# A change to a kernel

A Trainium2 kernel in raw Bass. Each change is traced through the code before it is run; then its result is given, and at the end why.

## The inputs

The reference program's inputs, by name, type and shape:

~~~text
L0_attn_x: float32 [16, 512, 128]
L0_attn_qkv_w: float32 [384, 128]
L0_attn_qkv_b: float32 [384]
L0_attn_proj_w: float32 [128, 128]
L0_attn_proj_b: float32 [128]
L0_ffn_router_w: float32 [160, 128]
L0_ffn_expert_bias: float32 [160]
L0_ffn_w_gate: float32 [160, 64, 128]
L0_ffn_w_down: float32 [160, 128, 64]
L0_ffn_w_gate_shared: float32 [64, 128]
L0_ffn_w_down_shared: float32 [128, 64]
L0_c: float32 [16, 128]
L0_wmod: float32 [128, 768]
~~~

## The kernel

This version passes the check below. Parts that the changes do not touch are left out, as marked.

~~~python
from contextlib import ExitStack
import concourse.bass as bass
import concourse.mybir as mybir
from concourse.alu_op_type import AluOpType as ALU
F32, BF16, I32, U32 = mybir.dt.float32, mybir.dt.bfloat16, mybir.dt.int32, mybir.dt.uint32
ACT = mybir.ActivationFunctionType
AX = mybir.AxisListType
P = 128
NB, S, D = 16, 512, 128
NT = S // P
H, HD = 16, 8
NE, TOPK, INTER = 160, 8, 64
GRP = 4
LATE = 14
SPAN = S * TOPK // P
NPAGE1 = NE + LATE * SPAN
NPAGE = 2 * NE + NB * SPAN
NGRP1, NGRP = NPAGE1 // GRP, NPAGE // GRP
PCOL1 = -(-LATE * SPAN // P)
PCOL = PCOL1 - (-(NB - LATE) * SPAN // P)
SLOTS = 8
MAXROW = 48
Q_RUNS = ((0, (0, 0, 0)), (3, (1, 1)), (5, (2,)))
K_RUNS = ((0, (0, 1, 2)), (3, (0, 1)), (5, (0,)))
EPS = 1e-5
SCALE = 1.0 / HD ** 0.5
NEG = -3.0e38
WROW = INTER + D
PACK = GRP * INTER + GRP * D // 2
TAKEN = float(2 ** 18)
TILES = 8
DEEP = 10
SLOT = 3
SWITCH = 28
PUTS = 64
class Events:
    def __init__(self, sem, names):
        self.sem, self.names, self.k = sem, names, 0
    def done(self, ins, name):
        assert self.names[self.k % len(self.names)] == name, (name, self.names[self.k % len(self.names)])
        self.k += 1
        ins.then_inc(self.sem, 1)
    def wait(self, eng, name, n):
        wait(eng, self.sem, n * len(self.names) + self.names.index(name) + 1)
def wait(eng, sem, value):
    if value > 0:
        eng.wait_ge(sem, value)
def merge(*streams):
    timed = []
    for order, (steps, start, end, *lag) in enumerate(streams):
        share = (end - start) / len(steps)
        for k, step in enumerate(steps):
            for j, (name, f) in enumerate(step.items()):
                at = start + share * (k + 0.5 + j * (lag[0] if lag else 0.9) / max(len(step) - 1, 1))
                timed.append((at, order, k, j, {name: f}))
    return [t[-1] for t in sorted(timed, key=lambda t: t[:4])]
def run(eng_name, eng, steps):
    for step in steps:
        if eng_name in step:
            step[eng_name](eng)
def build(nc, x, wts, brow, wexp, wpack, wds, const, constb, restb, out):
    with ExitStack() as ctx:
        def sb(name, shape, dt=F32):
            return ctx.enter_context(nc.sbuf_tensor(name, shape, dt))
        def sem(name):
            return ctx.enter_context(nc.semaphore(name))
        qd = nc.dram_tensor("q_stacks", (NB, 2, 64, 8 * S), BF16, kind="Internal").ap()
        kd = nc.dram_tensor("k_stacks", (NB, 2, 64, 8 * S), BF16, kind="Internal").ap()
        pages = nc.dram_tensor("pages", (NPAGE * P, D), F32, kind="Internal").ap()
        results = nc.dram_tensor("results", (NPAGE * P, D), F32, kind="Internal").ap()
        eb_d = nc.dram_tensor("eb_parts", (1, 3 * NE), BF16, kind="Internal").ap()
        ends_d = nc.dram_tensor("page_ends", (1, NB * NE), F32, kind="Internal").ap()
        table_d = nc.dram_tensor("page_table", (PCOL * P,), I32, kind="Internal").ap()
        nw = wts.shape[1]
        w_all = sb("w_all", [P, nw])
        col = {}
        at = 0
        for name, width in (("wq", D), ("wqr", D), ("wk", D), ("wkr", D), ("wv", D), ("wp", D), ("rw", NE),
                            ("wmod", 6 * D), ("cT", NB), ("wgs", INTER), ("bq", 1), ("bqr", 1), ("bk", 1),
                            ("bkr", 1), ("bp", 1), ("bv", 1)):
            col[name] = w_all[:, at:at + width]
            at += width
        assert at == nw
        eb_row = sb("eb_row", [1, NE])
        eb_part = sb("eb_part", [3, NE], BF16)
        wds_sb = sb("wds_sb", [P, D])
        c_all = sb("c_all", [P, const.shape[1]])
        cosT, sinT = c_all[:, 0:S], c_all[:, S:2 * S]
        ident = c_all[:, 2 * S:2 * S + P]
        iota_e = c_all[:, 2 * S + P:2 * S + P + NE]
        page_no = c_all[:, 2 * S + P + NE:2 * S + P + NE + PCOL]
        cb_all = sb("cb_all", [P, 10 * P], BF16)
        identb, upper, onesb, pick_lo, pick_hi, late = (cb_all[:, i * P:(i + 1) * P] for i in range(6))
        mask_w = cb_all[:, 6 * P:10 * P]
        shelf = sb("shelf", [P, 10, S], BF16)
        part = {"q": shelf[:, 0:3, :], "k": shelf[:, 3:6, :]}
        masked, rest_rows = shelf[:, 6:8, :], shelf[:, 8:10, :]
        work = sb("work", [P, 6, S])
        ones_row = sb("ones_row", [1, P])
        zero_row = sb("zero_row", [1, NE])
        mhalf = sb("mhalf", [P, NT])
        silu_c = sb("silu_c", [P, NB])
        sig_c = sb("sig_c", [P, NB])
        mod = sb("mod", [P, 6, NB])
        gsign = sb("gsign", [P, 2, NB])
        gabs = sb("gabs", [P, 2, NB])
        gneg = sb("gneg", [P, 2, NB])
        ga_bp = sb("ga_bp", [P, NB])
        bpv = sb("bpv", [P, 1])
        xr = sb("xr", [P, NB * NT, D])
        vh = sb("vh", [P, NB, S])
        qm = sb("qm", [P, 2, 2, S], BF16)
        km = sb("km", [P, 2, 2, S], BF16)
        qe = sb("qe", [P, 2, 2, S], BF16)
        ke = sb("ke", [P, 2, 2, S], BF16)
        prob = sb("prob", [P, 20, S])
        v_ext = sb("v_ext", [P, NT, H, 32])
        stat = sb("stat", [P, NT, 6])
# ... lines 119 to 121 left out
        xn = work[:, 0, :].rearrange("p (t d) -> p t d", d=D)
# ... lines 123 to 129 left out
        onorm = sb("onorm", [P, NT, D])
# ... lines 131 to 136 left out
        xn2 = sb("xn2", [P, NT, D])
        h2T = sb("h2T", [P, S])
        h2 = sb("h2", [P, NT, D])
        logit = sb("logit", [P, NT, NE])
        free_rows = sb("free_rows", [P, GRP, D])
        logit_cut = on_att[:, :, :].rearrange("p a t -> p (a t)")[:, 0:NT * NE].rearrange("p (t k) -> p t k", k=NE)
        chosen = sb("chosen", [P, NT, NE], BF16)
        v8 = sb("v8", [P, NT, TOPK])
        i8 = sb("i8", [P, NT, TOPK], U32)
        j8 = sb("j8", [P, NT, TOPK], U32)
        hit = sb("hit", [P, NT, TOPK, TOPK])
        pos8 = sb("pos8", [P, NT, TOPK])
        sg = sb("sg", [P, NT, TOPK])
        sg_sum = sb("sg_sum", [P, NT])
        pos_s = sb("pos_s", [P, NT * TOPK], U32)
        pos_all = sb("pos_all", [P, NB, NT * TOPK], U32)
        wts_all = sb("wts_all", [P, NB, NT * TOPK])
        step_p = sb("step_p", [P, 2, NE])
        place = xn2[:, :, :].rearrange("p t d -> p (t d)")[:, 0:2 * NE].rearrange("p (t k) -> p t k", k=NE)
        junk = on_att[:, :, :].rearrange("p a t -> p (a t)").bitcast(BF16)[:, 0:TOPK * NE] \
            .rearrange("p (k e) -> p k e", k=TOPK)
# ... lines 158 to 168 left out
        s_w, s_const, s_x, s_zero, s_set, s_zfill, s_rest = (
            sem(n) for n in ("s_w", "s_const", "s_x", "s_zero", "s_set", "s_zfill", "s_rest"))
        s_modd, s_modp, s_moda = sem("s_modd"), sem("s_modp"), sem("s_moda")
        s_eb, s_ebd = sem("s_eb"), sem("s_ebd")
        pre_d = Events(sem("pre_d"), ["stats", "aggr", "var", "xn", "q_a", "q_b", "q", "k_a", "k_b", "k"])
        pre_g = Events(sem("pre_g"), ["rstd", "q_rest", "q_3", "k_rest", "k_3"])
        pre_a = Events(sem("pre_a"), ["hT", "q_1", "q_2", "k_1", "v", "k_2"])
        pre_p = Events(sem("pre_p"), ["T", "q_a", "q_b", "k_a", "k_b", "v"])
        s_store = {"q": sem("s_store_q"), "k": sem("s_store_k")}
        s_mxp, s_mxd = sem("s_mxp"), sem("s_mxd")
        fin_d = Events(sem("fin_d"), ["m1", "rest", "m2", "m3"])
        s_finp, s_fina, s_mstore = sem("s_finp"), sem("s_fina"), sem("s_mstore")
        s_ldm = [sem(f"s_ldm{c}") for c in range(4)]
        s_lde = [sem(f"s_lde{c}") for c in range(4)]
        s_exp, s_exa = sem("s_exp"), sem("s_exa")
        s_pv, s_ov, s_ot, s_rd, s_on, s_vx = (sem(n) for n in ("s_pv", "s_ov", "s_ot", "s_rd", "s_on", "s_vx"))
        post_p = Events(sem("post_p"), ["onT", "proj", "attT", "h2T", "log0", "log1", "cnt", "bc", "z0", "z1", "h2"])
        post_a = Events(sem("post_a"), ["onT", "att", "h2T", "h2T_keep", "log0", "log1", "sig", "bc", "h2"])
        post_d = Events(sem("post_d"), ["x1", "stats", "aggr", "var", "xn", "v8", "i8", "cut", "chosen",
# ... lines 188 to 190 left out
                                        "pos_s", "pos_all", "wts", "same"])
        post_g = Events(sem("post_g"), ["rstd", "hit", "four", "two", "wts"])
        s_scat = sem("s_scat")
        s_ends = sem("s_ends")
        s_tab, s_tabd, s_pos = [sem("s_tab1"), sem("s_tab2")], [sem("s_tabd1"), sem("s_tabd2")], sem("s_pos")
        s_new = sem("s_new")
# ... lines 197 to 200 left out
        def plain_rows(e, n):
            for w, d in enumerate((qd, kd)):
                e.dma_start(d[bass.ds(n, 1), :, MAXROW:64].rearrange("o a r (g t) -> (r g) (o a) t", t=S),
                            rest_rows[:, w:w + 1, :].broadcast_to([P, 2, S])).then_inc(s_rest, 16)
        setup = [
            {"sp": lambda e: [
                e.dma_start(xr[:, 0:NT, :], x[0].rearrange("(t p) d -> p t d", p=P)).then_inc(s_x, 16),
                e.dma_start(w_all[:, :], wts).then_inc(s_w, 16),
# ... lines 209 to 230 left out
            {"act": lambda e: [e.wait_ge(s_w, 16),
                               e.activation(sig_c[:, :], col["cT"], ACT.Exp, scale=-1.0).then_inc(s_moda, 1)]},
            {"dve": lambda e: [e.wait_ge(s_moda, 1),
# ... lines 234 to 237 left out
                               e.tensor_tensor(silu_c[:, :], sig_c[:, :], col["cT"], ALU.mult).then_inc(s_modd, 1)]},
            {"pe": lambda e: [e.wait_ge(s_modd, 3),
                              [e.matmul(MB[:, j * NB:(j + 1) * NB], col["wmod"][:, j * D:(j + 1) * D], silu_c[:, :],
# ... lines 241 to 243 left out
            {"dve": lambda e: [
# ... lines 245 to 247 left out
                e.tensor_scalar(gsign[:, :, :], mod[:, 2::3, :], 0.0, 2.0, ALU.is_ge, ALU.mult).then_inc(s_modd, 1),
                e.tensor_scalar(gneg[:, :, :], mod[:, 2::3, :], -1.0, 0.25, ALU.mult, ALU.max).then_inc(s_modd, 1),
# ... lines 250 to 252 left out
                e.scalar_tensor_tensor(out=mod[:, 2::3, :], in0=gsign[:, :, :], scalar=-1.0, in1=gabs[:, :, :],
                                       op0=ALU.add, op1=ALU.mult).then_inc(s_modd, 1),
# ... lines 255 to 257 left out
                e.tensor_scalar(ga_bp[:, :], mod[:, 2, :], bpv[:, 0:1], None, ALU.mult).then_inc(s_modd, 1)]},
            {"dve": lambda e: [
                e.wait_ge(s_const, 80),
                e.tensor_scalar(rows[:, 0, 1, :], iota_e[0:1, :], float(P), float(P), ALU.mult, ALU.add).then_inc(s_set, 1),
# ... lines 262 to 275 left out
        def xtile(n, t):
            return xr[:, bass.ds(n * NT + t, 1), :].rearrange("p o d -> p (o d)")
        def seq(n):
            return xr[:, bass.ds(n * NT, NT), :]
        def mcol(j, n):
            return mod[:, j, bass.ds(n, 1)]
# ... lines 282 to 294 left out
        def clear(e, z):
            dst = pages[bass.ds(z * (ZG * GRP * P), ZG * GRP * P), :].rearrange("(b p r) c -> p b (r c)", b=ZG, p=P)
            src = free_rows[:, :, :].rearrange("p (o r) c -> p o (r c)", o=1).broadcast_to([P, ZG, GRP * D])
# ... lines 298 to 306 left out
        def pre(n):
            steps = []
            def ln(e):
                if n in X_DONE:
                    e.wait_ge(s_x, X_DONE[n])
                pre_p.wait(e, "T", n - 1)
# ... lines 313 to 327 left out
            def norm(e, half):
                if half == 0:
                    pre_g.wait(e, "rstd", n)
                    pre_p.wait(e, "T", n - 1)
                for t in (2 * half, 2 * half + 1):
                    last = e.tensor_scalar(xn[:, t, :], xtile(n, t), mv[:, t, 0:1], rstd[:, t:t + 1],
                                           ALU.subtract, ALU.mult)
                if half == 1:
                    pre_d.done(last, "xn")
            def tr(e):
# ... lines 338 to 345 left out
                pre_p.done(last, "T")
            def modulate(e):
                pre_p.wait(e, "T", n)
                if n == 0:
                    e.wait_ge(s_modd, MODDONE)
                pre_a.done(e.activation(hT[:, :], MA[:, :], ACT.Identity, bias=mcol(0, n), scale=mcol(1, n)), "hT")
# ... lines 352 to 354 left out
            for w, prev in (("q", None), ("k", "q")):
# ... lines 356 to 361 left out
                def rope_a(e, w=w):
# ... lines 363 to 365 left out
                    pre_d.done(e.scalar_tensor_tensor(out=rot_a[:, :], in0=MA[:, :], scalar=col["b" + w], in1=cosT,
                                                      op0=ALU.add, op1=ALU.mult), w + "_a")
# ... lines 368 to 370 left out
                def rope_b(e, w=w):
                    pre_p.wait(e, w + "_b", n)
                    pre_d.done(e.scalar_tensor_tensor(out=rot_b[:, :], in0=MA[:, :], scalar=col["b" + w + "r"],
                                                      in1=sinT, op0=ALU.add, op1=ALU.mult), w + "_b")
# ... lines 375 to 378 left out
                def part1(e, w=w):
                    pre_d.wait(e, w, n)
                    wait(e, s_store[w], 16 * 6 * n)
                    pre_a.done(e.activation(part[w][:, 0, :], full[:, :], ACT.Identity), w + "_1")
# ... lines 383 to 387 left out
                def part2(e, w=w):
                    pre_g.wait(e, w + "_rest", n)
                    pre_a.done(e.activation(part[w][:, 1, :], rest[:, :], ACT.Identity), w + "_2")
# ... lines 391 to 394 left out
                def store(e, w=w):
                    pre_g.wait(e, w + "_3", n)
                    stacks = (qd if w == "q" else kd)[bass.ds(n, 1)].rearrange("o a r (g t) -> (o a) r g t", t=S)
                    for first, parts in (Q_RUNS if w == "q" else K_RUNS):
                        m = len(parts)
                        for par in range(2):
                            dst = stacks[par, first * 8:(first + m) * 8].rearrange("(s r) g t -> (r g) s t", s=m)
                            src = part[w][par * 64:(par + 1) * 64, parts[0]:parts[0] + (1 if w == "q" else m), :]
                            e.dma_start(dst, src.broadcast_to([64, m, S]) if w == "q" and m > 1 else src) \
# ... lines 404 to 415 left out
            def v_keep(e):
                pre_p.wait(e, "v", n)
                pre_a.done(e.activation(vh[:, bass.ds(n, 1), :].rearrange("p o t -> p (o t)"), MA[:, :],
                                        ACT.Identity), "v")
# ... lines 420 to 439 left out
        def max_unit(n, g):
# ... lines 441 to 454 left out
            def reduce(e):
# ... lines 456 to 458 left out
                for h, i, c0 in pieces:
                    last = e.tensor_tensor_reduce(
                        out=masked[:, g % 2, c0:c0 + (i + 1) * P], in0=MX[g % 2][:, c0:c0 + (i + 1) * P],
                        in1=mask_w[:, S - (i + 1) * P:S], scale=1.0, scalar=NEG, op0=ALU.add, op1=ALU.max,
# ... lines 463 to 465 left out
        def max_end(n):
            def split(e):
# ... lines 468 to 470 left out
                fin_d.done(e.tensor_scalar(rmax_part[:, 0, :], flat, -1.0, None, ALU.mult), "m1")
                fin_d.wait(e, "m1", n)
                fin_d.done(e.scalar_tensor_tensor(out=rmax_rest[:, :], in0=flat, scalar=-1.0,
                                                  in1=rmax_part[:, 0, :], op0=ALU.mult, op1=ALU.subtract), "rest")
# ... lines 475 to 486 left out
            def keep(e):
                e.wait_ge(s_finp, n + 1)
                wait(e, s_mstore, 32 * n)
                e.activation(rmax_T[:, :], ma_b[0:64, 0:3 * P], ACT.Identity).then_inc(s_fina, 1)
            def store(e):
                wait(e, s_fina, n + 1)
                for par in range(2):
                    dst = qd[bass.ds(n, 1), par].rearrange("o r t -> (o r) t")[MAXROW:MAXROW + 3, :]
# ... lines 495 to 498 left out
        def stack(d, n, c):
            return d[bass.ds(n, 1)].rearrange("o a r t -> (o a r) t")[:, 2 * c * S:(2 * c + 2) * S]
# ... lines 501 to 511 left out
        def exp_unit(n, g):
# ... lines 513 to 525 left out
            def hide(e, pick, at):
# ... lines 527 to 531 left out
                if m == 2:
                    over = over.rearrange("p (m q) -> p m q", m=1).broadcast_to([P // 2, 2, P // 2])
# ... lines 534 to 541 left out
            def expo(e):
# ... lines 543 to 546 left out
                e.activation(prob[:, slot, :], ST[g % 3][:, :], ACT.Exp, scale=SCALE).then_inc(s_exa, 1)
# ... lines 548 to 558 left out
        def attend(q):
            n, c = divmod(q, 4)
            def vx(e):
# ... lines 562 to 565 left out
                e.activation(v_ext[:, :, 4 * c:4 * c + 4, 0:HD],
                             vh[:, bass.ds(n, 1), :].rearrange("p o (t h d) -> p (o t) h d", t=NT, d=HD)
                             [:, :, 4 * c:4 * c + 4, :], ACT.Identity).then_inc(s_vx, 1)
# ... lines 569 to 580 left out
            def take(e):
                e.wait_ge(s_pv, 4 * n + c + 1)
                wait(e, s_ot, 4 * n + c - 1)
                e.activation(oT[:, c % 2, :], PV[:, :], ACT.Identity).then_inc(s_ov, 1)
# ... lines 585 to 589 left out
            def norm(e):
# ... lines 591 to 597 left out
                e.tensor_tensor(onorm[:, :, 32 * c:32 * c + 32].rearrange("p t (g d) -> p t g d", g=4),
                                heads[:, :, :, 0:HD],
                                rden[:, :, :].rearrange("p t (g o) -> p t g o", o=1)
                                .broadcast_to([P, NT, 4, HD]), ALU.mult).then_inc(s_on, 1)
# ... lines 602 to 604 left out
        def core(i):
# ... lines 606 to 611 left out
            while todo_m or todo_e:
# ... lines 613 to 636 left out
        def scatter(e, n, t, k):
# ... lines 638 to 641 left out
            e.indirect_dma_start(
                out=pages, in_=h2[:, t, :], in_offset=None,
                out_offset=bass.IndirectOffsetOnAxis(ap=pos_s[:, t * TOPK + k:t * TOPK + k + 1], axis=0),
            ).then_inc(s_scat, 16)
        def ends_store(e, n):
            post_d.wait(e, "endp", n)
            e.dma_start(ends_d[:, bass.ds(n * NE, NE)], endp[:, n % 2, :]).then_inc(s_ends, 16)
        def over_rank(a):
            return a[:, :, :].rearrange("p t (k o) -> p t k o", o=1).broadcast_to([P, NT, TOPK, TOPK])
        def over_place(a):
            return a[:, :, :].rearrange("p t (o k) -> p t o k", o=1).broadcast_to([P, NT, TOPK, TOPK])
        def post(n):
            steps = []
            P_, A_, D_, G_ = post_p, post_a, post_d, post_g
# ... lines 656 to 661 left out
            def on_keep(e):
                P_.wait(e, "onT", n)
                D_.wait(e, "at1", n - 1)
                A_.done(e.activation(onT, MB[:, :], ACT.Identity), "onT")
# ... lines 666 to 669 left out
            def gate(e):
                P_.wait(e, "proj", n)
                A_.done(e.activation(att, MB[:, :], ACT.Identity, bias=ga_bp[:, bass.ds(n, 1)],
                                     scale=mcol(2, n)), "att")
            steps.append({"pe": proj, "act": gate})
# ... lines 675 to 679 left out
            def residual(e):
                P_.wait(e, "attT", n)
                D_.done(e.tensor_tensor(seq(n), seq(n), MB[:, :].rearrange("p (t d) -> p t d", d=D), ALU.add), "x1")
# ... lines 683 to 697 left out
            def norm(e, half):
                if half == 0:
                    G_.wait(e, "rstd", n)
                for t in (2 * half, 2 * half + 1):
                    last = e.tensor_scalar(xn2[:, t, :], xtile(n, t), mv2[:, t, 0:1], rstd2[:, t:t + 1],
                                           ALU.subtract, ALU.mult)
# ... lines 704 to 710 left out
            def modulate(e):
                P_.wait(e, "h2T", n)
                A_.done(e.activation(h2T[:, :], MB[:, :], ACT.Identity, bias=mcol(3, n), scale=mcol(4, n)), "h2T")
                wait(e, s_vx, 4 * (n + 1))
                A_.done(e.activation(vh[:, bass.ds(n, 1), :].rearrange("p o t -> p (o t)"), MB[:, :],
                                     ACT.Identity, bias=mcol(3, n), scale=mcol(4, n)), "h2T_keep")
            steps.append({"dve": lambda e: norm(e, 0)})
            steps += [{"dve": lambda e: norm(e, 1)}, {"pe": turn, "act": modulate}]
            for half in range(2):
# ... lines 720 to 729 left out
                def route_keep(e, half=half):
# ... lines 731 to 733 left out
                    A_.done(e.activation(logit[:, 2 * half:2 * half + 2, :],
                                         MB[:, 0:2 * NE].rearrange("p (t k) -> p t k", k=NE), ACT.Identity),
# ... lines 736 to 770 left out
            def sig(e):
                D_.wait(e, "v8", n)
                G_.wait(e, "hit", n - 1)
                A_.done(e.activation(sg[:, :, :], v8[:, :, :], ACT.Exp, scale=-1.0), "sig")
            def weigh(e):
                A_.wait(e, "sig", n)
                D_.done(e.tensor_scalar(sg[:, :, :], sg[:, :, :], 1.0, None, ALU.add), "w1")
                D_.wait(e, "w1", n)
                D_.done(e.reciprocal(sg[:, :, :], sg[:, :, :]), "w2")
                D_.wait(e, "w2", n)
                D_.done(e.tensor_reduce(sg_sum[:, :], sg[:, :, :], AX.X, ALU.add), "w3")
                D_.wait(e, "w3", n)
                D_.done(e.tensor_scalar(sg_sum[:, :], sg_sum[:, :], 1e-9, None, ALU.add), "w4")
                D_.wait(e, "w4", n)
                D_.done(e.reciprocal(sg_sum[:, :], sg_sum[:, :]), "w5")
            steps.append({"pe": count, "act": sig, "dve": weigh})
            now, then = n % 2, (n + 1) % 2
            paging = (
                ("total", lambda e: e.tensor_tensor(total[:, :], fill[:, :], MB[0:1, 0:NE], ALU.add)),
                ("newp_i", lambda e: e.tensor_scalar(newp_i[:, :], total[:, :], -0.5 - P / 2, 1.0 / P, ALU.add, ALU.mult)),
# ... lines 791 to 794 left out
                ("jump", lambda e: e.scalar_tensor_tensor(out=rows[:, now, 0, :], in0=curd[:, :], scalar=float(P),
                                                          in1=rows[:, now, 1, :], op0=ALU.mult, op1=ALU.subtract)),
                ("filled", lambda e: e.tensor_scalar(filled[:, :], fill[:, :], -float(P), None, ALU.add)),
                ("fill", lambda e: e.scalar_tensor_tensor(out=fill[:, :], in0=newp[:, :], scalar=-float(P),
                                                          in1=total[:, :], op0=ALU.mult, op1=ALU.add)),
                ("curd1", lambda e: e.scalar_tensor_tensor(out=curd[:, :], in0=endp[:, now, :], scalar=float(P),
                                                           in1=rows[:, now, 1, :], op0=ALU.mult, op1=ALU.subtract)),
                ("curd2", lambda e: e.scalar_tensor_tensor(out=curd[:, :], in0=newp[:, :], scalar=0.0, in1=curd[:, :],
                                                           op0=ALU.is_gt, op1=ALU.mult)),
                ("open", lambda e: e.tensor_tensor(rows[:, then, 1, :], rows[:, now, 1, :], curd[:, :], ALU.add)))
            def restart(e):
# ... lines 806 to 809 left out
                e.tensor_scalar(rows[:, now, 1, :], iota_e[0:1, :], float(P), float((NPAGE1 + 1) * P), ALU.mult, ALU.add) \
# ... lines 811 to 832 left out
            def spread_keep(e):
                P_.wait(e, "bc", n)
                D_.wait(e, "place1", n - 1)
                A_.done(e.activation(page_bc[:, :, :].rearrange("p a k -> p (a k)"), MB[:, 0:2 * NE],
                                     ACT.Identity), "bc")
# ... lines 838 to 841 left out
            for half in range(2):
# ... lines 843 to 854 left out
                def where(e, half=half):
                    z = MB[:, 0:2 * NE].rearrange("p (t k) -> p t k", k=NE)
                    wide = [page_bc[:, a:a + 1, :].broadcast_to([P, 2, NE]) for a in range(2)]
                    P_.wait(e, f"z{half}", n)
                    A_.wait(e, "bc", n)
                    D_.done(e.scalar_tensor_tensor(out=step_p[:, :, :], in0=z, scalar=TAKEN, in1=wide[0],
                                                   op0=ALU.is_ge, op1=ALU.mult), f"step{half}")
# ... lines 862 to 884 left out
            def back_keep(e):
                P_.wait(e, "h2", n)
                wait(e, s_scat, 16 * NT * TOPK * n)
                A_.done(e.activation(h2[:, :, :], MB[:, :].rearrange("p (t d) -> p t d", d=D), ACT.Identity), "h2")
            steps.append({"pe": back, "act": back_keep})
            def keep(e):
                D_.wait(e, "pos1", n)
                wait(e, s_scat, 16 * NT * TOPK * n)
                D_.done(e.tensor_scalar(pos_s[:, :], pos8[:, :, :].rearrange("p t k -> p (t k)"), -TAKEN, None, ALU.add), "pos_s")
                D_.done(e.tensor_scalar(pos_all[:, bass.ds(n, 1), :].rearrange("p o k -> p (o k)"),
                                        pos8[:, :, :].rearrange("p t k -> p (t k)"), -TAKEN, None, ALU.add), "pos_all")
                D_.done(e.scalar_tensor_tensor(out=sg[:, :, :], in0=sg[:, :, :], scalar=2.5,
                    in1=sg_sum[:, :].rearrange("p (t o) -> p t o", o=1).broadcast_to([P, NT, TOPK]),
                    op0=ALU.mult, op1=ALU.mult), "wts")
                G_.wait(e, "hit", n - 1)
                G_.wait(e, "wts", n - 1)
                D_.wait(e, "at1", n)
                D_.done(e.tensor_tensor(hit[:, :, :, :], over_rank(j8), over_place(i8), ALU.is_equal), "same")
            def same(e):
                D_.wait(e, "same", n)
                G_.done(e.tensor_tensor(hit[:, :, :, :], hit[:, :, :, :], over_place(sg), ALU.mult), "hit")
# ... lines 906 to 911 left out
                G_.done(e.tensor_tensor(wts_all[:, bass.ds(n, 1), :].rearrange("p o (k c) -> p (o k) c", c=1),
                                        flat[:, :, 0:1], flat[:, :, 1:2], ALU.add), "wts")
            steps.append({"dve": keep, "pool": same})
            return steps
        def scatters(n):
            return [{"pool": lambda e, t=t, k=k: scatter(e, n, t, k)} for t in range(NT) for k in range(TOPK)]
# ... lines 918 to 928 left out
        s_gbd, s_gbp, s_gba = (sem(n) for n in ("s_gbd", "s_gbp", "s_gba"))
        s_shu, s_sha, s_shw, s_shd, s_shx = (sem(n) for n in ("s_shu", "s_sha", "s_shw", "s_shd", "s_shx"))
        ones_sq = xn[:, 0, :]
        diag4 = hT[:, :].rearrange("p (a d) -> p a d", a=4)
        gb_half = [t[:, :, :, :].rearrange("p a h t -> p (a h t)").bitcast(F32).rearrange("p (n d) -> p n d", d=D)
# ... lines 934 to 936 left out
        def gate_step(q):
            def dg(e):
# ... lines 939 to 943 left out
                for a in range(4):
                    last = e.tensor_scalar(diag4[:, a, :], ident, mod[:, 5, 4 * q + a:4 * q + a + 1], None, ALU.mult)
# ... lines 946 to 953 left out
            def take(e):
# ... lines 955 to 958 left out
                e.activation(gb_half[half][:, at:at + 4, :].rearrange("p a d -> p (a d)"), MA[:, :],
                             ACT.Identity).then_inc(s_gba, 1)
            return {"dve": dg, "pe": mm, "act": take}
        hs = [rot_a, rot_b]
        wds_g = [full[:, 0:D], full[:, D:2 * D]]
        SH_UP, SH_DOWN = bank[5], [bank[6], bank[5]]
        def shared():
            up_steps, down_steps = [], []
            for m in range(NB // 2):
# ... lines 968 to 983 left out
                def scale(e, m=m, b=b):
# ... lines 985 to 988 left out
                    for half in range(2):
                        rows_ = slice(64 * half, 64 * half + 64)
                        last = e.tensor_tensor(wds_g[b][rows_, :], wds_sb[rows_, :], gb(2 * m + half)[rows_, :], ALU.mult)
                    last.then_inc(s_shw, 1)
                def down(e, m=m, b=b):
                    e.wait_ge(s_sha, m + 1)
                    e.wait_ge(s_shw, m + 1)
                    for t in range(NT):
                        for half in range(2):
                            rows_ = slice(64 * half, 64 * half + 64)
                            last = e.matmul(SH_DOWN[half][:, t * D:(t + 1) * D], hs[b][rows_, t * P:(t + 1) * P],
                                            wds_g[b][rows_, :], start=True, stop=True)
                    last.then_inc(s_shd, 1)
                def add(e, m=m, b=b):
                    e.wait_ge(s_shd, m + 1)
                    for half in range(2):
                        e.tensor_tensor(seq(2 * m + half), seq(2 * m + half),
                                        SH_DOWN[half][:, :].rearrange("p (t d) -> p t d", d=D), ALU.add) \
                         .then_inc(s_shx, 1)
                up_steps.append({"pe": up, "act": act, "dve": scale})
# ... lines 1009 to 1062 left out
        x_two = [arena[:, BASE[h] + HALFD * GRP * WROW:][:, 0:2 * GRP * D] for h in range(2)] \
# ... lines 1064 to 1068 left out
        y8 = vh[:, :, :].rearrange("p n t -> p (n t)").rearrange("p (i k d) -> p i k d", i=TILES, k=TOPK)
        o_sb = oT[:, :, :].rearrange("p a t -> p (a t)").rearrange("p (i d) -> p i d", d=D)
        s_wl = [sem(f"s_wl{g}") for g in range(DEEP)]
        s_xl = [sem(f"s_xl{m}") for m in range(SLOT)]
        s_ys = [sem(f"s_ys{r}") for r in range(2)]
        s_T, s_XD, s_XA, s_G, s_H, s_Y, s_YD, s_YA = (sem(n) for n in ("s_T", "s_XD", "s_XA", "s_G", "s_H", "s_Y", "s_YD", "s_YA"))
        LAST = NB - 1
        SETS = ((0, LATE, 0, PCOL1), (LATE, NB, PCOL1, PCOL))
        TABDONE = [2 * (last - first) + 2 for _, _, first, last in SETS]
        def table(k):
# ... lines 1079 to 1110 left out
            def expert(e):
                e.wait_ge(done, 2 * (c1 - c0))
                e.scalar_tensor_tensor(out=small[:, 2, c0:c1], in0=small[:, 1, c0:c1], scalar=-float(NE),
                                       in1=small[:, 0, c0:c1], op0=ALU.mult, op1=ALU.add).then_inc(done, 1)
                e.wait_ge(done, 2 * (c1 - c0) + 1)
                e.tensor_scalar(table_i[:, c0:c1], small[:, 2, c0:c1], float(P), float((NE - 1) * P), ALU.mult, ALU.min) \
# ... lines 1117 to 1129 left out
        NSTEP, FIRST, SPREAD = NGRP // 2, 15, 16
        def b_rows(d, m):
            return d[bass.ds(m * 2 * GRP * P, 2 * GRP * P), :].rearrange("(g p q) d -> p g (q d)", g=2, q=GRP)
# ... lines 1133 to 1139 left out
        def w_down(G, j):
            half = slice(64 * (j % 2), 64 * (j % 2) + 64)
            at = GRP * INTER + (j // 2) * D
            return w_in[G % DEEP][half, j, INTER:WROW] if entry(G) is not None else w_flat[G % DEEP][half, at:at + D]
        def weights_in(G):
            return 16 * sum(1 if entry(g) is None else GRP for g in range(G % DEEP, G + 1, DEEP))
        def b_load(e, k):
            at = entry(4 * k)
            if at is not None:
                _, wrow = nc.values_load_multi_w_load_instructions(
                    tab[0:1, bass.ds(at, 4 * GRP)], engines=[mybir.EngineType.SP],
                    min_val=0, max_val=(NE - 1) * P,
                    skip_runtime_bounds_check_because="every entry is a count, at least 0, and cut at the last expert")
            for g in range(4):
# ... lines 1154 to 1161 left out
                else:
                    for j in range(GRP):
                        e.dma_start(w_in[G % DEEP][:, j, :], wexp[bass.ds(wrow[g * GRP + j], P), :]) \
# ... lines 1165 to 1167 left out
        def rows_in(e, m):
            if m >= NSTEP:
# ... lines 1170 to 1173 left out
            if 2 * m == NGRP1:
                e.wait_ge(s_scat, 16 * NT * TOPK * NB)
            e.dma_start(x_two[m % SLOT].rearrange("p (g c) -> p g c", g=2), b_rows(pages, m)).then_inc(s_xl[m % SLOT], 16)
        def y_store(e, m):
            e.wait_ge(s_YD, m + 1)
            e.wait_ge(s_YA, m + 1)
            e.dma_start(b_rows(results, m), y_sb[:, m % 2, :, :].rearrange("p (g j) d -> p g (j d)", g=2)) \
             .then_inc(s_ys[m % 2], 16)
        def b_step(m):
            def tr(e):
                e.wait_ge(s_xl[m % SLOT], 16 * (m // SLOT + 1))
                if m == 0:
                    e.wait_ge(s_mxd, NB * 4 * UNITS)
                wait(e, s_XD, m)
                wait(e, s_XA, m)
                for two in range(2):
                    for q in range(GRP):
                        last = e.transpose(TX[two][:, :].rearrange("d (p q) -> d q p", q=GRP)[:, q, :],
                                           x_two[m % SLOT][:, (two * GRP + q) * D:(two * GRP + q + 1) * D], ident)
                last.then_inc(s_T, 1)
            def xt(e, two, s_mine):
                e.wait_ge(s_T, m + 1)
                wait(e, s_G, m - 1)
                if m == 1:
                    e.wait_ge(s_tabd[0], TABDONE[0])
                dst = x_T[m % 2][:, two * GRP * P:(two + 1) * GRP * P]
                if two == 0 and m < SWITCH:
                    e.tensor_copy(dst, TX[two][:, :]).then_inc(s_mine, 1)
                else:
                    wait(e, s_mine, m)
                    e.activation(dst, TX[two][:, :], ACT.Identity).then_inc(s_mine, 1)
            def gate(e, m=m - 1):
                e.wait_ge(s_XD, m + 1)
                e.wait_ge(s_XA, m + 1)
                wait(e, s_H, m)
                for two in range(2):
                    G = 2 * m + two
                    e.wait_ge(s_wl[G % DEEP], weights_in(G))
                    for j in range(GRP):
                        half, at = 64 * (j % 2), two * GRP // 2 + j // 2
                        last = e.matmul(GT[half:half + 64, at * P:(at + 1) * P], w_gate(G, j),
                                        x_T[m % 2][:, (two * GRP + j) * P:(two * GRP + j + 1) * P],
                                        start=True, stop=True)
                last.then_inc(s_G, 1)
            def silu(e, m=m - 1):
                e.wait_ge(s_G, m + 1)
                wait(e, s_Y, m)
                e.activation(h_g, GT[:, :], ACT.Silu).then_inc(s_H, 1)
            def down(e, m=m - 2):
                e.wait_ge(s_H, m + 1)
                wait(e, s_YD, m)
                wait(e, s_YA, m)
                for two in range(2):
                    for j in range(GRP):
                        half, at = 64 * (j % 2), two * GRP // 2 + j // 2
                        last = e.matmul(YP[j % 2][:, at * D:(at + 1) * D], h_g[half:half + 64, at * P:(at + 1) * P],
                                        w_down(2 * m + two, j), start=True, stop=True)
                last.then_inc(s_Y, 1)
            def y_out(e, par, s_mine, m=m - 2):
                e.wait_ge(s_Y, m + 1)
                wait(e, s_ys[m % 2], 16 * (m // 2))
                dst = y_sb[:, m % 2, par::2, :]
                src = YP[par][:, :].rearrange("p (j d) -> p j d", d=D)
                if par == 0 and m < SWITCH:
                    e.tensor_copy(dst, src).then_inc(s_mine, 1)
                else:
                    wait(e, s_mine, m)
                    e.activation(dst, src, ACT.Identity).then_inc(s_mine, 1)
            steps = []
            if m < NSTEP:
                even, odd = (lambda e: xt(e, 0, s_XD)), (lambda e: xt(e, 1, s_XA))
                steps.append({"pe": tr, "dve": even, "act": odd} if m < SWITCH else
                             {"pe": tr, "act": lambda e: [even(e), odd(e)]})
            if 0 <= m - 2 < NSTEP:
                even_y, odd_y = (lambda e: y_out(e, 0, s_YD)), (lambda e: y_out(e, 1, s_YA))
                steps.append({"pe": down, "dve": even_y, "act": odd_y} if m - 2 < SWITCH else
                             {"pe": down, "act": lambda e: [even_y(e), odd_y(e)]})
            if 0 <= m - 1 < NSTEP:
                steps.append({"pe": gate, "act": silu})
            if 0 <= m - 2 < NSTEP:
                steps.append({"act": lambda e: y_store(e, m - 2)})
# ... lines 1255 to 1261 stand in the diff
                e.wait_ge(s_pos, 5)
            for r in range(2):
                e.wait_ge(s_ys[r], 16 * ready)
            for t in range(NT):
                i, T = (n * NT + t) % TILES, n * NT + t
                if T < TILES:
                    e.wait_ge(s_shu, T + 1)
                sum_d.wait(e, "sum", T - TILES)
                for k in range(TOPK):
                    if k % 2 == 0:
                        e.wait_ge(s_Y, min(NGRP, NE // GRP + (T * TOPK + k) // 3) // 2)
                    e.indirect_dma_start(
# ... lines 1274 to 1285 stand in the diff
            sum_d.done(e.tensor_tensor(o_sb[:, i, :], o_sb[:, i, :], gb(n), ALU.mult), "gate")
            sum_d.wait(e, "gate", T)
            sum_d.done(e.tensor_tensor(o_sb[:, i, :], o_sb[:, i, :], xtile(n, t), ALU.add), "fin")
        def put(e, T):
            sum_d.wait(e, "fin", T)
            n, t, i = T // NT, T % NT, T % TILES
            e.dma_start(out[bass.ds(n, 1), t * P:(t + 1) * P, :].rearrange("o p d -> p (o d)"), o_sb[:, i, :]) \
             .then_inc(s_o[i], 16)
        def spread_rows(e):
            t = [buf.rearrange("p (n k) -> p n k", k=NT * TOPK).bitcast(I32)
                 for buf in (work[:, 0, :], work[:, 1, :], work[:, 2, :])]
            p_ = pos_all[:, :, :].bitcast(I32)
            e.wait_ge(s_gbp, 4)
            e.tensor_scalar(t[0], p_, 9, 9, ALU.logical_shift_right, ALU.logical_shift_left).then_inc(s_pos, 1)
            e.tensor_scalar(t[1], p_, 127, 2, ALU.bitwise_and, ALU.logical_shift_left).then_inc(s_pos, 1)
            e.tensor_scalar(t[2], p_, 7, 3, ALU.logical_shift_right, ALU.bitwise_and).then_inc(s_pos, 1)
            e.wait_ge(s_pos, 3)
# ... lines 1303 to 1308 stand in the diff
                    e.wait_ge(s_pv, 4 * NB - 1 + h)
                    if h == 0:
                        e.wait_ge(s_scat, 16 * NT * TOPK * LATE)
                    rows_in(e, h)
                    b_load(e, h)
                rows_in(e, 2)
                rows_in(e, 3)
                table_in(e, 0)
                stored = 0
                for k in range(2, NGRP // 4):
                    if k == 6:
                        run(name, e, table(1)[:1])
                    if k == NE // GRP // 4:
                        e.wait_ge(s_tab[0], 48)
                    if k == 20:
                        run(name, e, table(1)[1:])
                        table_in(e, 1)
                        e.wait_ge(s_tab[1], 48)
                    b_load(e, k)
                    while PUTS + 13 * stored // 4 < 4 * (k + 1) and stored < NB * NT:
                        put(e, stored)
                        stored += 1
                for T in range(stored, NB * NT):
                    put(e, T)
                for i in range(TILES):
                    e.wait_ge(s_o[i], 16 * NB * NT // TILES)
            if name == "pool":
                for n in range(NB):
                    gathers(e, n)
            if name in ("pe", "dve", "act"):
                for m in range(FIRST, NSTEP + 2):
# ... lines 1340 to 1350 stand in the diff
        def beside(steps, first):
            def step(e, f, steps_done):
                wait(e, s_T, steps_done)
                f(e)
            return [{"pool": lambda e, f=st["pool"], g=(first + 13 * k // len(steps)) // 2: step(e, f, g)}
                    for k, st in enumerate(steps)]
        shared_at = {}
        for k, st in enumerate(shared()):
            shared_at.setdefault(SPREAD + 1 + 7 * k // 8, []).append(st)
        def tail():
            return merge((core(NB), 0.0, 0.15, 0.95), (post(NB - 2)[HALF:], 0.0, 0.22, 0.6), (scatters(NB - 3)[SHARE:], 0.0, 0.2),
                         (post(NB - 1), 0.25, 0.7, 0.6), (beside(scatters(NB - 2), 0), 0.24, 0.62),
                         (beside(scatters(NB - 1), 15), 0.71, 1.0),
                         ([st for m in range(FIRST) for st in b_step(m)], 0.13, 1.0, 0.0))
        def program(name):
            def f(e):
                norm, turned = ({k: f for k, f in pre(0)[2].items() if (k == "dve") == first} for first in (True, False))
                run(name, e, setup[:2] + pre(0)[:1] + setup[2:4] + [pre(0)[1], norm] + setup[4:6] + [turned] + setup[6:])
                for i in range(-2, NB):
                    run(name, e, turn_a(i))
                run(name, e, tail())
                experts(e, name)
            return f
        block = ctx.enter_context(nc.Block())
        block.sync(program("sp"))
        block.gpsimd(program("pool"))
        block.tensor(program("pe"))
        block.vector(program("dve"))
        block.scalar(program("act"))
def kernel(L0_attn_x, L0_attn_qkv_w, L0_attn_qkv_b, L0_attn_proj_w, L0_attn_proj_b, L0_ffn_router_w,
           L0_ffn_expert_bias, L0_ffn_w_gate, L0_ffn_w_down, L0_ffn_w_gate_shared, L0_ffn_w_down_shared,
           L0_c, L0_wmod):
    import ml_dtypes
    import numpy as np
    import concourse.bacc as bacc
    from concourse.bass_utils import run_bass_kernel_spmd
    a = lambda v: np.asarray(v)
    qkv_w, qkv_b = a(L0_attn_qkv_w), a(L0_attn_qkv_b)
    h2, par, d = np.arange(8), np.arange(2), np.arange(HD)
    order = ((2 * h2[None, None, :] + par[:, None, None]) * HD + d[None, :, None]).reshape(-1)
    turned = ((2 * h2[None, None, :] + par[:, None, None]) * HD + ((d + HD // 2) % HD)[None, :, None]).reshape(-1)
    wq, wk, wv = qkv_w[0:D], qkv_w[D:2 * D], qkv_w[2 * D:3 * D]
    bq, bk, bv = qkv_b[0:D], qkv_b[D:2 * D], qkv_b[2 * D:3 * D]
    wts = np.concatenate([
        wq[order].T, wq[turned].T, wk[order].T, wk[turned].T, wv.T, a(L0_attn_proj_w).T, a(L0_ffn_router_w).T,
        a(L0_wmod), a(L0_c).T, a(L0_ffn_w_gate_shared).T, bq[order][:, None], bq[turned][:, None],
        bk[order][:, None], bk[turned][:, None], a(L0_attn_proj_b)[:, None], bv[:, None]], axis=1)
    wg, wd = a(L0_ffn_w_gate).transpose(0, 2, 1), a(L0_ffn_w_down).transpose(0, 2, 1)
    wexp = np.concatenate([wg, np.concatenate([wd, wd], axis=1)], axis=2).reshape(NE * P, WROW)
    gates = wg.reshape(NE // GRP, GRP, P, INTER).transpose(0, 2, 1, 3).reshape(NE * P // GRP, GRP * INTER)
    downs = wd.reshape(NE // GRP, GRP // 2, P, D).transpose(0, 2, 1, 3).reshape(NE * P // GRP, GRP * D // 2)
    wpack = np.concatenate([gates, downs], axis=1)
    freqs = (1.0 / 10000.0 ** (np.arange(HD // 2, dtype=np.float32) / np.float32(HD // 2))).astype(np.float32)
    angle = np.arange(S, dtype=np.float32)[:, None] * freqs[None, :]
    dd = order % HD
    cos = np.cos(angle).astype(np.float32).T[dd % (HD // 2)]
    sin = np.sin(angle).astype(np.float32).T[dd % (HD // 2)] * np.where(dd < HD // 2, -1.0, 1.0)[:, None]
    column = np.arange(PCOL)
    page_no = np.where(column < PCOL1, NE + column * P, NPAGE1 + NE + (column - PCOL1) * P)[None, :] + np.arange(P)[:, None]
    const = np.concatenate([cos, sin, np.eye(P), np.tile(np.arange(NE), (P, 1)), page_no], axis=1).astype(np.float32)
    r, c = np.arange(P)[:, None], np.arange(P)[None, :]
    pick_lo = np.tile(np.eye(P // 2, P), (2, 1))
    late = np.where(np.arange(P // 2)[:, None] > np.arange(P)[None, :], -1e9, 0.0)
    cut = P // 2 + P * np.arange(NT)
    at = np.arange(S)
    q_rest, k_rest = np.zeros((64 - MAXROW, S)), np.ones((64 - MAXROW, S))
    q_rest[3:3 + NT] = np.where(at[None, :] < cut[:, None], -1e9, 0.0)
    k_rest[3:3 + NT] = at[None, :] >= cut[:, None]
    restb = np.concatenate([np.repeat(q_rest, 8, axis=0), np.repeat(k_rest, 8, axis=0)], axis=1).astype(ml_dtypes.bfloat16)
    constb = np.concatenate([np.eye(P), (r < c) + TAKEN * (r == c), np.ones((P, P)), pick_lo, np.roll(pick_lo, P // 2, axis=1), np.tile(late, (2, 1)),
                             np.zeros((P, S - P)),
                             np.where(c > r, -1e9, 0.0)], axis=1).astype(ml_dtypes.bfloat16)
    arrays = {"x": a(L0_attn_x), "wts": wts, "brow": a(L0_ffn_expert_bias)[None, :],
              "wexp": wexp, "wpack": wpack, "wds": np.concatenate([a(L0_ffn_w_down_shared).T] * 2, axis=0), "const": const, "constb": constb, "restb": restb}
    arrays = {k: np.ascontiguousarray(v) for k, v in arrays.items()}
    nc = bacc.Bacc("TRN2", target_bir_lowering=False, num_devices=1)
    ins = [nc.dram_tensor(k, v.shape, mybir.dt.from_np(v.dtype), kind="ExternalInput").ap()
           for k, v in arrays.items()]
    out = nc.dram_tensor("out", (NB, S, D), F32, kind="ExternalOutput").ap()
    build(nc, *ins, out)
    return run_bass_kernel_spmd(nc, [arrays], core_ids=[0]).results[0]["out"]
~~~

## The check

Each version is built for the chip and then run in the instruction-level simulator with its race detector on. The run must end, and the outputs must be finite and agree with the reference within bounds. A version can fail by a data race, a semaphore race, a deadlock, NaN or inf, wrong values, a read of memory that it has not written, or a refusal by the build. The simulator fills memory that was never written with NaN and refuses most reads of bytes that still belong to an earlier tile.

## Change 1, to the kernel above

~~~diff
--- before.py
+++ after.py
@@ -1255,7 +1255,8 @@
             return steps
         s_gt = [sem(f"s_gt{i}") for i in range(TILES)]
         s_o = [sem(f"s_o{i}") for i in range(TILES)]
-        sum_d = Events(sem("sum_d"), ["mul", "sum", "gate", "fin"])
+        s_weighed = sem("s_weighed")
+        sum_d = Events(sem("sum_d"), ["sum", "gate", "fin"])
         def gathers(e, n):
             ready = (NE // GRP if n < LATE else 2 * NE // GRP) // 4 + SPAN // GRP // 4 * (n + 1)
             if n == 0:
@@ -1274,12 +1275,18 @@
                         out=y8[:, i, k, :], out_offset=None, in_=results[0:ready * 4 * GRP * P, :],
                         in_offset=bass.IndirectOffsetOnAxis(ap=pos_all[:, n, t * TOPK + k:t * TOPK + k + 1], axis=0),
                     ).then_inc(s_gt[i], 16)
+        def weigh(e, T):
+            n, t, i = T // NT, T % NT, T % TILES
+            e.wait_ge(s_gt[i], 16 * TOPK * (T // TILES + 1))
+            if T == 0:
+                post_g.wait(e, "wts", LAST)
+            for k in range(TOPK):
+                last = e.activation(y8[:, i, k, :], y8[:, i, k, :], ACT.Identity,
+                                    scale=wts_all[:, n, t * TOPK + k:t * TOPK + k + 1])
+            last.then_inc(s_weighed, 1)
         def combine(e, T):
             n, t, i = T // NT, T % NT, T % TILES
-            weights = wts_all[:, bass.ds(n, 1), t * TOPK:(t + 1) * TOPK].rearrange("p o (k c) -> p (o k) c", c=1)
-            e.wait_ge(s_gt[i], 16 * TOPK * (T // TILES + 1))
-            sum_d.done(e.tensor_tensor(y8[:, i, :, :], y8[:, i, :, :], weights.broadcast_to([P, TOPK, D]), ALU.mult), "mul")
-            sum_d.wait(e, "mul", T)
+            e.wait_ge(s_weighed, T + 1)
             wait(e, s_o[i], 16 * (T // TILES))
             sum_d.done(e.tensor_reduce(o_sb[:, i, :], y8[:, i, :, :].rearrange("p k d -> p d k"), AX.X, ALU.add), "sum")
             sum_d.wait(e, "sum", T)
@@ -1303,6 +1310,8 @@
             e.tensor_tensor(t[0], t[0], t[1], ALU.add).then_inc(s_pos, 1)
             e.wait_ge(s_pos, 4)
             e.tensor_tensor(p_, t[0], t[2], ALU.add).then_inc(s_pos, 1)
+        def weigh_at(T):
+            return 30 + 7 * (T + 1) // 4
         def experts(e, name):
             if name == "sp":
                 for h in range(2):
@@ -1340,11 +1349,19 @@
                     run(name, e, b_step(m))
                     if m in shared_at:
                         run(name, e, shared_at[m])
+                    if name == "act":
+                        for T in range(NB * NT):
+                            if weigh_at(T) == m:
+                                weigh(e, T)
                     if m == SPREAD and name == "dve":
                         post_g.wait(e, "wts", LAST)
                         spread_rows(e)
                     if m == SWITCH + 2:
                         run(name, e, table(1) if name == "dve" else [])
+            if name == "act":
+                for T in range(NB * NT):
+                    if weigh_at(T) >= NSTEP + 2:
+                        weigh(e, T)
             if name == "dve":
                 for T in range(NB * NT):
                     combine(e, T)
~~~

### Trace

1. The diff in order.
 - Hunk 1: adds semaphore `s_weighed`; `sum_d` goes from four names to three, dropping "mul".
 - Hunk 2: adds `weigh(e, T)`, which waits on `s_gt[i]`, waits once for `wts`, and issues eight `e.activation` calls in place on `y8[:, i, k, :]` with `scale=wts_all[...]`. `combine` loses its `s_gt` wait and multiply, and waits for `s_weighed`.
 - Hunk 3: adds `weigh_at(T) = 30 + 7 * (T + 1) // 4`.
 - Hunk 4: on "act", `weigh` runs after `b_step(m)` where `weigh_at(T) == m`; the rest run after the loop.

2. Constants. SPAN = 512*8/128 = 32, NPAGE = 320 + 512 = 832, NGRP = 208, NSTEP = 104. The expert loop `range(FIRST, NSTEP + 2)` covers m = 15..105. `weigh_at` gives 31, 33, 35, 37, 38, 40, 42, 44 for T = 0..7, then 51 for T = 11, 105 for T = 42 and 107 for T = 43. So T = 0..42 sit inside the loop and T = 43..63 follow it. Every T is issued once, in ascending order.

3. Is each operand legal? `y8` is a view of `vh`, F32 in SBUF, and the scale is a [P, 1] column of `wts_all`, F32 in SBUF. The Trainium skill's ScalarE page allows a per-partition pointer scale with func(scale*in + bias). Input and output coincide exactly, element by element. Closed.

4. Who writes the weights before ScalarE reads them? `same` on Pool ends with "wts". `post_g.wait(e, "wts", LAST)` at T == 0 covers all sixteen sequences, and later `weigh` calls follow it in ScalarE's stream. The gathered rows are covered by `s_gt[i] >= 16 * TOPK * (T // TILES + 1)`: 128 for T = 0..7, 256 for T = 8. Eight gathers of 16 per tile give exactly that.

5. Can the gather of T+8 fill its slot while T is in use? `sum_d.wait(e, "sum", T - TILES)` gives value 1 for T = 8, the sum of tile 0. That sum waits `s_weighed >= 1`, attached to the eighth activation. The skill calls ScalarE's queue strict FIFO, so the last increment stands for the eight. Tile 8's gathers thus cannot pass the activations or the reduce of tile 0. For T < 8 the value is not positive and `wait` skips it. Closed.

6. Does the Events renumbering hold? `combine` emits "sum", "gate", "fin" in that order, and `put` waits "fin": 3T + 3. Events are consistent.

7. Can ScalarE block on a gather that needs later ScalarE work? For n < 14, ready = 12 + 2n, so steps through 23 + 4n must be stored. The last such `y_store` is issued in `b_step(25 + 4n)`. The first weigh of that n is at 31 + 7n. The pacing wait on `s_Y` for T = 42, k = 6 is (40 + 114)//2 = 77, reached in `b_step(78)`, before 105. `s_shu` concerns only T < 8. The Pool side closes.

8. SP is the other consumer: `put` waits "fin" in the same stream that issues `b_load`. Previously "fin" depended on gathers and VectorE; now it also depends on ScalarE's position. When is put(T) issued? The condition is `PUTS + 13 * stored // 4 < 4 * (k + 1)`, checked after `b_load(e, k)`. T first goes at k = 16 + 13T//16.
 - T = 0, 1: k = 16. `b_load(16)` has supplied groups 64..67, weights of steps 32 and 33. Weighs are after b_step 31 and 33. b_step(33) gates step 32 and needs groups 64, 65. Weights suffice.
 - T = 2: k = 17, weigh at 35. T = 3: k = 18, weigh at 37. Both gate steps within the loaded weights.
 - T = 6: 64 + 19 = 83 < 84, k = 20. Weigh follows b_step(42), whose `tr` needs row step 42. Whether that row is already requested depends on the `rows_in` calls in left-out lines, so this case stays open.

9. Is there a T where weights alone decide it? b_step(m) contains gate(m-1), and `silu` waits `s_G >= m`. Take T = 11. The put condition is 64 + 143//4 = 99. At k = 23, 99 < 96 is false; at k = 24, 99 < 100 is true. So SP issues put(11) after b_load(24) and before b_load(25). b_load(24) covers `entry(4 * k)` and the four groups from 96 to 99, since `range(4)` and `wrow[g * GRP + j]` span `4 * GRP` entries. `weigh_at(11)` = 30 + 84//4 = 51.

10. ScalarE reaches weigh(11) only after b_step(51). In that step `gate` runs with m = 50 and G = 100: `e.wait_ge(s_wl[G % DEEP], weights_in(G))`, which counts group 100's loads. These belong to b_load(25). PE therefore stalls at `s_wl[0]`, `s_G` stays at 50, and ScalarE stalls in `silu` at `e.wait_ge(s_G, m + 1)`, value 51. weigh(11) is not issued, `s_weighed` stays below 12, VectorE waits in combine(11), fin(11) (value 36) is missing, and SP stays in put(11) ahead of b_load(25). The cycle is SP put(11), VectorE combine(11), ScalarE b_step(51), PE gate(50), SP b_load(25).

11. Could another stream supply group 100? Weight loads are printed only in `b_load`, called only on SP, k = 0..51, which covers 208 groups exactly. Could the loop skip put(11)? No; the `while` drains every tile due at k. The pattern repeats and widens: T = 42 goes at k = 50 (200 < 204), but its weigh follows b_step(105), which needs b_load(51). The puts advance 13/8 step per tile against 7/4 for the weighs. The hang is independent of timing.

12. Weighing. The slot reuse and operand checks close, and no race or bad read was found before the stall. The cycle at T = 11 is certain on every schedule, and T = 6 may already close one through the rows. The run is forecast to stop in a deadlock.

Verdict before the run: it deadlocks (chance of passing: 3 in 100).

### Result

The version deadlocked.

~~~text
DeadlockException: Deadlock detected!
simulate(): machine quiescent with 5 timeline(s) still parked — deadlock:
  Core 0: DVE waits for ACT, ACT waits for PE, PE waits for SP, SP waits for DVE.
  Core 0: DVE is stuck at I-25966 (EventSemaphore, just before kernel.py:1291): s_weighed (Sem199) is 11 and must be >= 12. ACT I-29725 (Activation, kernel.py:1284) would add 1, but comes 19 instructions after I-29697, where ACT is stuck; 52 more instructions would add to it.
  Core 0: ACT is stuck at I-29697 (EventSemaphore, just before kernel.py:1204): s_T (Sem175) is 51 and must be >= 52. PE I-19345 (Matmult, kernel.py:1191) would add 1, but comes 8 instructions after I-19337, where PE is stuck; 52 more instructions would add to it.
  Core 0: PE is stuck at I-19337 (EventSemaphore, just before kernel.py:1191): s_xl0 (Sem170) is 272 and must be >= 288. SP I-3139 (DMACopy, kernel.py:1176) would add 16, but comes 19 instructions after I-3061, where SP is stuck; 17 more instructions would add to it.
  Core 0: SP is stuck at I-3061 (DMACopy, kernel.py:1299): sum_d (Sem200) is 33 and must be >= 36. DVE I-25967 (TensorReduce, kernel.py:1291) would add 1, but comes 1 instruction after I-25966, where DVE is stuck; 158 more instructions would add to it.
  Core 0: PL is stuck at I-8375 (EventSemaphore, just before kernel.py:1274): sum_d (Sem200) is 33 and must be >= 34. DVE I-25967 (TensorReduce, kernel.py:1291) would add 1, but comes 1 instruction after I-25966, where DVE is stuck; 158 more instructions would add to it.
~~~

## Trying a fix

Step 11 found this cycle: s_weighed 11 below 12 and sum_d 33 below 36 are combine(11) and put(11). One correction to step 10: PE stops earlier, in b_step(51)'s `tr`, for rows (s_xl0 272 below 288). `weigh_at` must rise slower than the puts.

~~~diff
--- before.py
+++ after.py
@@ -1312,5 +1312,5 @@
             e.tensor_tensor(p_, t[0], t[2], ALU.add).then_inc(s_pos, 1)
         def weigh_at(T):
-            return 30 + 7 * (T + 1) // 4
+            return 30 + 3 * (T + 1) // 2
         def experts(e, name):
             if name == "sp":
~~~

put(T) follows b_load(16 + 13T//16), whose weights reach b_step(34 + 2(13T//16)); rows likely match, as at 50. The new weigh stays below that: 33 against 34 at T = 1, 48 against 50 at T = 11. Gathers still precede: T = 44 needs b_step(80), weighed at 97; T = 50 onward follow the loop. Remaining risk: left-out row waits or a later hidden race. Chance of passing: 88 in 100.

The patched version passed the check.

It was step 10 that spelled out the cycle; step 11 ruled out ways around it. A lower slope is not required as such: each weigh in the loop may stand only behind steps whose rows and weights SP issues before it waits in that tile's put. The run confirms that this `weigh_at`, with slope 3/2 against the puts' 13/8, breaks the cycle; the patched version was not run on a chip. The patch cures the fault and keeps the weighting on ScalarE; tiles 0 to 49, formerly 0 to 42, now have their place inside the loop. The forecast's "rows likely match" rests on left-out `rows_in` calls; passing does not settle that general bound.

## Why change 1 failed

The rule comes from the code and the messages: each engine's stream blocks at an unmet wait, so nothing that a waited-for result needs may stand behind that wait in the same stream. Before the change, the multiply in `combine` waited for the gathers through `s_gt`, and the gathers' `s_ys` and `s_Y` waits for tile 11 ask for steps well before 51. The semaphore waits belong to the program itself, so a chip would hang too (not run).

The trace in hindsight. Steps 9 to 11 decided it: put(11) precedes b_load(25), while weigh(11) follows b_step(51). The four engines of the cycle and the tile are right, but step 10 names the wrong waits inside it, and its "PE gate(50)" should be PE's `tr` of step 51. "PE therefore stalls at `s_wl[0]`" is false: `tr` comes before `gate` in b_step(51), so the `s_wl` wait is not reached. "ScalarE stalls in `silu`" is false as well: it stops in `xt`, on `s_T`.

Step 8 left T = 6 open because `rows_in` calls were left out. The result settles it: `s_weighed` reached 11, so tiles 0 to 10 were weighed.

To carry over. When work is moved into another engine's paced loop, recompute for each item whether a stream that waits on its result still has to issue anything which that loop step or an earlier one needs, and check every wait of the step (here the rows as well as the weights).
